# Dynamic convolution block with shared and top-two routed expert layers

A Trainium2 kernel in raw Bass, and a series of changes to it. Each change is traced through the code, then its result is given.

The `attention` part runs over two halves of the tokens, each in two phases of 16 steps. The first phase normalises, projects filter taps and forms unnormalised softmax weights in `probs`; the second multiplies masked weights `am` by block rows `xbd` into `pso`, turns the result through `ot` into `psb`, divides by the sums into `av`, normalises, adds the residual and computes router logits. Every engine passes its functions to `skewed`, which runs them at fixed offsets in a prologue, a `Fori` loop and an epilogue, with `q` choosing one of two buffers. Semaphores counted by `then_inc` and `wait_ge` order the engines, and initial `sem_inc` calls stand for buffers that start free. Later parts route tokens to their two best experts, run the shared and selected experts and combine them.

## The inputs

The reference program's inputs, by name, type and shape:

~~~text
L0_attn_x: float32 [4, 2048, 256]
L0_attn_w_lin: float32 [496, 256]
L0_ffn_gate_w: float32 [16, 256]
L0_ffn_w_gate_up: float32 [16, 256, 256]
L0_ffn_w_down: float32 [16, 128, 256]
L0_ffn_shared_w_gate: float32 [704, 256]
L0_ffn_shared_w_up: float32 [704, 256]
L0_ffn_shared_w_down: float32 [256, 704]
L0_ffn_shared_gate_w: float32 [1, 256]
~~~

## The kernel

This version passes the check below. Parts that the changes do not touch are left out, as marked.

~~~python
from contextlib import ExitStack
import concourse.bass as bass
from concourse import mybir
F32 = mybir.dt.float32
F32R = mybir.dt.float32r
U32 = mybir.dt.uint32
I32 = mybir.dt.int32
ALU = mybir.AluOpType
ACT = mybir.ActivationFunctionType
AX = mybir.AxisListType
P = 128
BATCH, SEQ, C = 4, 2048, 256
T = BATCH * SEQ
HEADS, KS, HC = 16, 31, 16
CC = C // P
J = 32
HALVES = 2
NB = T // J // HALVES
NBB = SEQ // J
HS, NG = 4, 4
SLOT_C = C // HS
MW = SLOT_C + HS
CB = 8
NCH = NB // CB
NT = T // P
FF, E, MF = 704, 16, 128
FT = 6
FL = FF - (FT - 1) * P
GW = 18
TOPK = 2
NBLK = T * TOPK // P + E - 1
SLOTS = (NBLK + 1) * P
SPARE = NBLK + 1 + E
PACK, PACK_BITS = 5, 4
EPS = 1e-5
CONSTS = 8 + 4 * HS
# ... lines 37 to 39 left out
def build_program(nc, x, wd, gw, wsh, wdn, we, out):
    first_d = nc.dram_tensor("first_stores", [32, P, 4], F32).ap()
    xn_d = nc.dram_tensor("xn_scratch", [BATCH, NBB + 1, J, C], F32).ap()
    yn_d = nc.dram_tensor("yn_scratch", [NT, P, C], F32).ap()
    ynt_d = nc.dram_tensor("ynt_scratch", [NT, P, CC, P], F32).ap()
    x2_d = nc.dram_tensor("x2_scratch", [NT, P, C], F32).ap()
    sh_d = nc.dram_tensor("shared_scratch", [NT // 2, P, C], F32).ap()
    xg_d = nc.dram_tensor("sorted_rows", [(SPARE + E) * P, C], F32).ap()
    yg_d = nc.dram_tensor("expert_rows", [SLOTS, C], F32).ap()
    with ExitStack() as ctx:
        def sb(name, shape, dt=F32):
            return ctx.enter_context(nc.sbuf_tensor(name, shape, dt))
# ... lines 52 to 61 left out
        pb = [ctx.enter_context(nc.psum_tensor(f"bank{i}", [P, 512], F32)) for i in range(8)]
        top = TopTwo(nc, logits, sb, ctx.enter_context(nc.semaphore("top_step")))
        attention(nc, x, wd, gw, first_d, xn_d, yn_d, ynt_d, x2_d, ident, ones, neg_half, eps, logits, top, pb)
        sems = {n: ctx.enter_context(nc.semaphore("sh_" + n)) for n in Shared.SEMS}
        yt = sb("yt", [P, 2, 4, CC, P])
        cleared = ctx.enter_context(nc.semaphore("cleared"))
# ... lines 68 to 71 left out
        with ExitStack() as inner:
            eh = inner.enter_context(nc.sbuf_tensor("eh", [P, E, 3 * C], F32R))
            el = inner.enter_context(nc.sbuf_tensor("el", [P, E, 3 * C], F32R))
# ... lines 75 to 77 left out
class TopTwo:
    EARLY = NT - 8
# ... lines 80 to 106 left out
def skewed(eng, count, *work):
    lead, lag = max(0, *(o for o, _ in work)), max(0, *(-o for o, _ in work))
    def step(i, q):
        for offset, f in work:
            if not isinstance(i, int) or 0 <= i + offset < count:
                f(i + offset, (q + offset) % 2)
    U = 4 if count - lead - lag >= 8 else 2
    turns = (count - lead - lag) // U
    for i in range(-lead, lag):
        step(i, i % 2)
    with eng.Fori(0, turns) as k:
        for u in range(U):
            step(k * U + (lag + u), (lag + u) % 2)
    for i in range(lag + U * turns, count + lag):
        step(i, i % 2)
def attention(nc, x, wd, gw, first_d, xn_d, yn_d, ynt_d, x2_d, ident, ones, neg_half, eps, logits, top, pb):
    x_blk = x.rearrange("(h u) (b j) c -> h (u b) j c", h=HALVES, j=J)
    x_nat = x.rearrange("a (n p) c -> (a n) p c", p=P)
    with ExitStack() as ctx:
        def sb(name, shape, dt=F32):
            return ctx.enter_context(nc.sbuf_tensor(name, shape, dt))
        def sem(name):
            return ctx.enter_context(nc.semaphore(name))
# ... lines 130 to 140 left out
        mx = sb("mx", [P, 2, 2, HEADS])
        ew = sb("ew", [P, 2, 2, NG, HS, J])
        probs = sb("probs", [P, NB, NG, J])
        xbd = sb("xbd", [P, 2, CB + 1, MW, NG])
        am = sb("am", [P, 2, NG, CB, 2, J])
        mask = sb("mask", [P, 2, J])
        ot = sb("ot", [P, 2, NG, CB * J])
        xr = sb("xr", [P, 2, 2, C])
        rs = sb("rs", [P, 2, HEADS])
        av = sb("av", [P, 2, 2, C])
        st2 = sb("st2", [P, 2, 2, 6])
        mv2 = sb("mv2", [P, 2, 4, 2])
        rstd2 = sb("rstd2", [P, 2, 4])
        shift2 = sb("shift2", [P, 2, 4])
        x2 = sb("x2", [P, 2, 2, C])
        st3 = sb("st3", [P, 2, 2, 6])
        yn = sb("yn", [P, 2, 2, C])
        ynt = sb("ynt", [P, 2, 2, CC, P])
        gws = sb("gws", [P, CC, GW])
        pick = sb("a_pick", [P, top.EARLY, E])
        rest = sb("a_rest", [P, top.EARLY, E])
        zero = sb("zero", [P, C])
        names = """ve_passed sp_passed w_in w_hi w_lo zeros consts gw_in padded
            x_in0 x_in1 st_ok mv_ok var_ok dev_ok norm_ok xn_ok xn_out0 xn_out1
            psx_full xth_ok xtl_ok psl_full mx_ok sub_ok exp_ok pse_full probs_ok
            xs_in0 xs_in1 am_ok am3_ok pso_full ot_ok psb_full rs_ok av_ok st2_ok mv2_ok var2_ok dev2_ok norm2_ok
            z_ok xr_in0 xr_in1 x2_ok st3_ok mv3_ok yn_ok psy_full ynt_ok psg_full lg_ok
            x2_out0 x2_out1 yn_out0 yn_out1 ynt_out0 ynt_out1""".split()
        s = {n: sem(n) for n in names}
        block = ctx.enter_context(nc.Block())
        psx, psl, pse = pb[0:2], (pb[2:4], pb[4:6]), pb[6:8]
        pso, psb, psy = (pb[0:2], pb[2:4]), pb[4:6], pb[6:8]
        NPR = J // 2
        xn_rows = xn_d.rearrange("a b j c -> (a b) j c")
        @block.sync
        def _(sp):
            sp.dma_start(wraw[:], wd).then_inc(s["w_in"], 16)
            sp.dma_start(gws[:], gw).then_inc(s["gw_in"], 16)
            sp.wait_ge(s["consts"], CONSTS)
            with sp.Fori(0, HALVES) as h:
                def load_x(i, q):
                    sp.wait_ge(s["xn_ok"], (h * NPR + i) * 2 + 2)
                    sp.dma_start(xt[:, q], x_blk[h, :, bass.ds(i * 2, 2), :]).then_inc(s[f"x_in{q}"], 16)
                def store_xn(i, q):
                    sp.wait_ge(s["xn_ok"], (h * NPR + i) * 2 + 6)
                    for u in range(2):
                        sp.dma_start(xn_d[h * 2 + u, 1:, bass.ds(i * 2, 2), :],
                                     xn[64 * u:64 * u + 64, q]).then_inc(s[f"xn_out{q}"], 16)
                skewed(sp, NPR, (4, load_x), (2, store_xn))
                sp.wait_ge(s["zeros"], 1)
                for u in range(2):
# ... lines 192 to 195 left out
                def load_xs(i, q):
                    n = h * NCH + i
                    sp.wait_ge(s["pso_full"], n + 1)
                    start = h * (2 * (NBB + 1)) + i * CB + i // (NCH // 2)
                    for k in range(HS):
                        sp.dma_start(xbd[32 * k:32 * k + 32, q, :, HC * k:HC * k + HC, :].rearrange("p b r g -> p b (r g)"),
                                     xn_rows[bass.ds(start, CB + 1), :, k * SLOT_C:(k + 1) * SLOT_C].rearrange("b j c -> j b c")
                                     ).then_inc(s[f"xs_in{q}"], 16)
                def load_xr(i, q):
# ... lines 205 to 215 left out
                def store_ynt(i, q):
                    n = h * NCH + i
                    sp.wait_ge(s["ynt_ok"], n * 2 + 2)
                    sp.dma_start(ynt_d[bass.ds(n * 2, 2)].rearrange("n p c t -> p n c t"), ynt[:, q]).then_inc(s[f"ynt_out{q}"], 16)
                skewed(sp, NCH, (2, load_xs), (0, load_xr), (-2, store_x2), (-4, store_yn), (-5, store_ynt))
            for q in range(2):
                for name in ("x2_out", "yn_out", "ynt_out"):
                    sp.wait_ge(s[f"{name}{q}"], HALVES * NCH * 8 + 16)
        @block.gpsimd
        def _(po):
# ... lines 226 to 230 left out
            nc.gpsimd.memset(xbd[:], 0.0).then_inc(s["consts"], 1)
            nc.gpsimd.memset(mask[:], 1.0).then_inc(s["consts"], 1)
            nc.gpsimd.iota(top.iota[:], pattern=[[-1, E]], base=E, channel_multiplier=0).then_inc(s["consts"], 1)
            po.wait_ge(s["zeros"], 1)
# ... lines 235 to 238 left out
            for k in range(HS):
                part = slice(32 * k, 32 * k + 32)
                po.wait_ge(s["consts"], done)
                nc.gpsimd.memset(xbd[part, :, :, SLOT_C + k:SLOT_C + k + 1, :], 1.0).then_inc(s["consts"], 1)
                nc.gpsimd.affine_select(out=mask[part, 0], in_=mask[part, 0], compare_op=ALU.is_ge, fill=0.0, base=-2,
                                        pattern=[[-1, J]], channel_multiplier=1).then_inc(s["consts"], 1)
                nc.gpsimd.affine_select(out=mask[part, 1], in_=mask[part, 1], compare_op=ALU.is_ge, fill=0.0, base=0,
                                        pattern=[[1, J]], channel_multiplier=-1).then_inc(s["consts"], 1)
                done += 3
                po.wait_ge(s["consts"], done)
                nc.gpsimd.affine_select(out=mask[part, 1], in_=mask[part, 1], compare_op=ALU.is_ge, fill=0.0, base=J - 2,
                                        pattern=[[-1, J]], channel_multiplier=1).then_inc(s["consts"], 1)
                done += 1
            po.wait_ge(s["consts"], CONSTS)
            def scales(n, q, mv_, rstd_, shift_, k, lo, hi):
                w = hi - lo
                nc.gpsimd.tensor_tensor(rstd_[:, q, lo:hi], mv_[:, q, lo:hi, 1], eps[:, 0:w], ALU.add).then_inc(s[f"var{k}_ok"], 1)
                nc.gpsimd.tensor_tensor(shift_[:, q, lo:hi], zero[:, 0:w], mv_[:, q, lo:hi, 0], ALU.subtract).then_inc(s[f"var{k}_ok"], 1)
                po.wait_ge(s[f"var{k}_ok"], n * 2 + 2)
                nc.gpsimd.tensor_tensor(rstd_[:, q, lo:hi], rstd_[:, q, lo:hi], neg_half[:, 0:w], ALU.pow).then_inc(s[f"dev{k}_ok"], 1)
                po.wait_ge(s[f"dev{k}_ok"], n + 1)
                nc.gpsimd.tensor_tensor(shift_[:, q, lo:hi], shift_[:, q, lo:hi], rstd_[:, q, lo:hi], ALU.mult).then_inc(s[f"norm{k}_ok"], 1)
            po.sem_inc(s["x2_ok"], 4)
            with po.Fori(0, HALVES) as h:
                def residual(i, q):
                    n = h * NCH + i
                    po.wait_ge(s[f"xr_in{q}"], (n - q) * 8 + 16)
                    po.wait_ge(s[f"x2_out{q}"], (n - q) * 8 + 16)
                    po.wait_ge(s["yn_ok"], n * 2 + 2)
                    for t in range(2):
                        po.wait_ge(s["z_ok"], n * 2 + t + 1)
                        nc.gpsimd.tensor_tensor(x2[:, q, t], av[:, q, t], xr[:, q, t], ALU.add).then_inc(s["x2_ok"], 1)
                def nothing(i, q):
                    pass
                def scales1(i, q):
                    n = h * NPR + i
                    po.wait_ge(s["mv_ok"], n * 2 + 2)
                    scales(n, q, mv, rstd, shift, "", 0, 2)
                def scales23(i, q):
                    fresh, old = not isinstance(i, int) or i < NCH, not isinstance(i, int) or i >= 2
                    if fresh:
                        po.wait_ge(s["mv2_ok"], (h * NCH + i) * 2 + 2)
                    if old:
                        po.wait_ge(s["mv3_ok"], (h * NCH + i - 2) * 2 + 2)
                    scales(h * (NCH + 2) + i, q, mv2, rstd2, shift2, 2, 0 if fresh else 2, 4 if old else 2)
                def masked_last(i, q):
                    n = h * NCH + i
                    po.wait_ge(s["probs_ok"], (h + 1) * J)
                    po.wait_ge(s["pso_full"], n + 1)
                    nc.gpsimd.tensor_tensor(
                        am[:, q, NG - 1],
                        probs[:, bass.ds(i * CB, CB), NG - 1, None, :].to_broadcast([P, CB, 2, J]),
                        mask[:, None].to_broadcast([P, CB, 2, J]), ALU.mult).then_inc(s["am3_ok"], 1)
                skewed(po, NPR, (3, scales1))
                skewed(po, NCH, (1, masked_last), (-2, residual), (-1, scales23), (-3, nothing))
                for i in range(2):
                    scales23(NCH + i, i)
        @block.vector
        def _(ve):
            for name, places in (("xtl_ok", 2), ("sub_ok", 4), ("av_ok", 2)):
                ve.sem_inc(s[name], places)
            ve.wait_ge(s["w_hi"], 1)
            nc.vector.tensor_tensor(wl[:], wraw[:], wh[:].bitcast(F32), ALU.subtract).then_inc(s["w_lo"], 1)
            with ve.Fori(0, HALVES) as h:
                def spread(i, q):
                    for u in range(2):
                        m = (h * NPR + i) * 2 + u
                        ve.wait_ge(s["psl_full"], m + 5)
                        nc.vector.tensor_reduce(mx[:, q, u], psl[q][u][:].rearrange("p (h r) -> p h r", r=J), AX.X, ALU.max
                                                ).then_inc(s["mx_ok"], 1)
                    for u in range(2):
                        m = (h * NPR + i) * 2 + u
                        ve.wait_ge(s["mx_ok"], m + 1)
                        ve.wait_ge(s["pse_full"], m + 1)
                        nc.vector.tensor_tensor(
                            ew[:, q, u].rearrange("p g k r -> p k g r"),
                            psl[q][u][:].rearrange("p (k g r) -> p k g r", k=HS, g=NG),
                            mx[:, q, u].rearrange("p (k g) -> p k g", k=HS)[:, :, :, None].to_broadcast([P, HS, NG, J]),
                            ALU.subtract).then_inc(s["sub_ok"], 1)
                def low(i, q):
                    for u in range(2):
                        ve.wait_ge(s["xth_ok"], (h * NPR + i) * 2 + u + 1)
                        nc.vector.tensor_tensor(xtl[:, q, u], psx[u][:, 0:C], xth[:, q, u].bitcast(F32),
                                                ALU.subtract).then_inc(s["xtl_ok"], 1)
                def moments(i, q):
                    n = h * NPR + i
                    ve.wait_ge(s[f"x_in{q}"], (n - q) * 8 + 16)
                    for u in range(2):
                        nc.vector.bn_stats(st[:, q, u], xt[:, q, u]).then_inc(s["st_ok"], 1)
                    for u in range(2):
                        wait_apart(ve, s["ve_passed"], s["st_ok"], n * 2 + u + 1)
                        nc.vector.bn_aggr(mv[:, q, u], st[:, q, u]).then_inc(s["mv_ok"], 1)
                skewed(ve, NPR, (-1, spread), (1, low), (3, moments))
                def masked(i, q):
                    n = h * NCH + i
                    ve.wait_ge(s["probs_ok"], (h + 1) * J)
                    ve.wait_ge(s["pso_full"], n + 1)
                    for g in range(NG - 1):
                        nc.vector.tensor_tensor(
                            am[:, q, g],
                            probs[:, bass.ds(i * CB, CB), g, None, :].to_broadcast([P, CB, 2, J]),
                            mask[:, None].to_broadcast([P, CB, 2, J]), ALU.mult).then_inc(s["am_ok"], 1)
                def divided(i, q):
                    for t in range(2):
                        m = (h * NCH + i) * 2 + t
                        pv = psb[t][:, 0:NG * MW].rearrange("p (g w) -> p g w", g=NG)
                        ve.wait_ge(s["psb_full"], m + 1)
                        nc.vector.reciprocal(rs[:, t].rearrange("p (k g) -> p g k", g=NG),
                                             pv[:, :, SLOT_C:MW]).then_inc(s["rs_ok"], 1)
                        ve.wait_ge(s["rs_ok"], m + 1)
                        nc.vector.tensor_tensor(
                            av[:, q, t].rearrange("p (k g r) -> p g k r", k=HS, g=NG),
                            pv[:, :, 0:SLOT_C].rearrange("p g (k r) -> p g k r", k=HS),
                            rs[:, t].rearrange("p (k g) -> p g k", g=NG)[:, :, :, None].to_broadcast([P, NG, HS, HC]),
                            ALU.mult).then_inc(s["av_ok"], 1)
                    for t in range(2):
                        m = (h * NCH + i) * 2 + t
                        ve.wait_ge(s["av_ok"], m + 3)
                        nc.vector.bn_stats(st2[:, q, t], av[:, q, t]).then_inc(s["st2_ok"], 1)
                    for t in range(2):
                        m = (h * NCH + i) * 2 + t
                        wait_apart(ve, s["ve_passed"], s["st2_ok"], m + 1)
                        nc.vector.bn_aggr(mv2[:, q, t], st2[:, q, t]).then_inc(s["mv2_ok"], 1)
                def moments3(i, q):
                    n = h * NCH + i
                    ve.wait_ge(s["norm2_ok"], h * (NCH + 2) + i + 1)
                    for t in range(2):
                        ve.wait_ge(s["x2_ok"], n * 2 + t + 5)
                        nc.vector.bn_stats(st3[:, q, t], x2[:, q, t]).then_inc(s["st3_ok"], 1)
                    for t in range(2):
                        wait_apart(ve, s["ve_passed"], s["st3_ok"], n * 2 + t + 1)
                        nc.vector.bn_aggr(mv2[:, q, 2 + t], st3[:, q, t]).then_inc(s["mv3_ok"], 1)
                skewed(ve, NCH, (1, masked), (-1, divided), (-2, moments3))
            ve.wait_ge(s["consts"], CONSTS)
            top.done(ve, nc.vector.tensor_copy(top.rev[:], top.iota[:]))
# ... lines 374 to 376 left out
        def _(act):
            act.preload_act_table(ACT.Exp)
            for name, places in (("xn_ok", 4), ("yn_ok", 4), ("lg_ok", 2)):
                act.sem_inc(s[name], places)
            act.wait_ge(s["w_in"], 16)
            nc.scalar.activation(wh[:], wraw[:], ACT.Copy).then_inc(s["w_hi"], 1)
# ... lines 383 to 385 left out
            with act.Fori(0, HALVES) as h:
                def normal(i, q):
# ... lines 388 to 390 left out
                    for u in range(2):
                        nc.scalar.activation(xn[:, q, u].rearrange("p (k r g) -> p k g r", k=HS, g=NG),
                                             xt[:, q, u].rearrange("p (k g r) -> p k g r", k=HS, g=NG), ACT.Identity, scale=rstd[:, q, u:u + 1],
                                             bias=shift[:, q, u:u + 1]).then_inc(s["xn_ok"], 1)
                def high(i, q):
# ... lines 396 to 400 left out
                def exps(i, q):
                    for u in range(2):
                        act.wait_ge(s["sub_ok"], (h * NPR + i) * 2 + u + 5)
                        nc.scalar.activation(ew[:, q, u], ew[:, q, u], ACT.Exp).then_inc(s["exp_ok"], 1)
                def keep(i, q):
                    for u in range(2):
                        act.wait_ge(s["pse_full"], (h * NPR + i) * 2 + u + 5)
                        nc.scalar.activation(probs[:, :, :, bass.ds(i * 2 + u, 1)].rearrange("p b g j -> p g b j"),
                                             pse[u][:].rearrange("p (g b j) -> p g b j", g=NG, j=1),
                                             ACT.Copy).then_inc(s["probs_ok"], 1)
                skewed(act, NPR, (-2, keep), (1, high), (-1, exps), (2, normal))
                def put_logits(i, q):
                    for t in range(2):
                        m = (h * NCH + i) * 2 + t
                        act.wait_ge(s["psg_full"], m + 1)
                        nc.scalar.activation(logits[:, bass.ds(m, 1), :], psy[t][:, None, C:C + GW], ACT.Copy).then_inc(s["lg_ok"], 1)
                def centred(i, q):
                    act.wait_ge(s["norm2_ok"], h * (NCH + 2) + i + 1)
                    for t in range(2):
                        nc.scalar.activation(av[:, q, t], av[:, q, t], ACT.Identity, scale=rstd2[:, q, t:t + 1],
                                             bias=shift2[:, q, t:t + 1]).then_inc(s["z_ok"], 1)
                def normal2(i, q):
                    n = h * NCH + i
                    act.wait_ge(s["norm2_ok"], h * (NCH + 2) + i + 3)
                    act.wait_ge(s[f"yn_out{q}"], (n - q) * 8 + 16)
                    for t in range(2):
# ... lines 427 to 435 left out
                def take(i, q):
                    n = h * NCH + i
                    for k in range(2):
                        act.wait_ge(s["pso_full"], n + 3)
                        nc.scalar.activation(ot[0:MW, q, 2 * k:2 * k + 2, :],
                                             pso[q][k][0:MW, :].rearrange("p (g t) -> p g t", g=2), ACT.Copy
                                             ).then_inc(s["ot_ok"], 1)
                skewed(act, NCH, (-6, put_logits), (-2, centred), (-4, normal2), (-5, turned), (0, take))
        @block.tensor
        def _(pe):
            pe.wait_ge(s["consts"], CONSTS)
            pe.wait_ge(s["w_lo"], 1)
            pe.wait_ge(s["gw_in"], 16)
            for name, places in (("psl_full", 4), ("pse_full", 4), ("pso_full", 2)):
                pe.sem_inc(s[name], places)
            with pe.Fori(0, HALVES) as h:
                def turn_x(i, q):
                    for u in range(2):
                        m = (h * NPR + i) * 2 + u
                        pe.wait_ge(s["xn_ok"], m + 5)
                        pe.wait_ge(s["xtl_ok"], m + 1)
                        for c in range(CC):
                            ins = nc.tensor.transpose(psx[u][:, c * P:(c + 1) * P], xn[:, q, u, c * P:(c + 1) * P], ident[:])
                        ins.then_inc(s["psx_full"], 1)
                def taps(i, q):
                    for u in range(2):
                        m = (h * NPR + i) * 2 + u
                        pe.wait_ge(s["xtl_ok"], m + 3)
                        pe.wait_ge(s["sub_ok"], m + 1)
                        k = 0
                        for c in range(CC):
                            for a, w in ((xth, wh), (xth, wl), (xtl, wh)):
                                ins = nc.tensor.matmul(psl[q][u][:], a[:, q, u, c * P:(c + 1) * P],
                                                       w[:, c, :, bass.ds(31 - (i * 2 + u), J)],
                                                       start=(k == 0), stop=(k == 5))
                                k += 1
                        ins.then_inc(s["psl_full"], 1)
                def turn_e(i, q):
                    for u in range(2):
                        pe.wait_ge(s["exp_ok"], (h * NPR + i) * 2 + u + 1)
                        for g in range(NG):
                            ins = nc.tensor.transpose(pse[u][:, g * P:(g + 1) * P],
                                                      ew[:, q, u, g].rearrange("p k r -> p (k r)"), ident[:])
                        ins.then_inc(s["pse_full"], 1)
                skewed(pe, NPR, (-2, turn_e), (1, turn_x), (0, taps))
                def products(i, q, k):
                    n = h * NCH + i
                    pe.wait_ge(s[f"xs_in{q}"], (n - q) * (8 * HS) + 16 * HS)
                    pe.wait_ge(s["am_ok"], (n + 1) * (NG - 1))
                    if k == 1:
                        pe.wait_ge(s["am3_ok"], n + 1)
                    for g in (2 * k, 2 * k + 1):
                        o = pso[q][k][0:MW, (g % 2) * CB * J:(g % 2 + 1) * CB * J]
                        mov = am[:, q, g].rearrange("p b s j -> p (b s j)")
                        for b in range(-1, CB):
                            lo, hi = max(b, 0) * J, min(b + 2, CB) * J
                            m0 = 64 * b + 32 if b >= 0 else 0
                            ins = nc.tensor.matmul(o[:, lo:hi], xbd[:, q, b + 1, :, g], mov[:, m0:m0 + hi - lo],
                                                   start=(g % 2 == 0 and b < 0), stop=(g % 2 == 1 and b == CB - 1),
                                                   skip_group_check=True)
                    if k == 1:
                        ins.then_inc(s["pso_full"], 1)
                def turn_out(i, q):
                    n = h * NCH + i
                    pe.wait_ge(s["ot_ok"], n * 2 + 2)
                    for t in range(2):
                        pe.wait_ge(s["av_ok"], n * 2 + t + 1)
                        for g in range(NG):
                            ins = nc.tensor.transpose(psb[t][:, g * MW:(g + 1) * MW], ot[0:MW, q, g, t * P:(t + 1) * P],
                                                      ident[0:MW, 0:MW])
                        ins.then_inc(s["psb_full"], 1)
                def turn_yn(i, q):
                    for t in range(2):
                        m = (h * NCH + i) * 2 + t
                        pe.wait_ge(s["yn_ok"], m + 5)
                        pe.wait_ge(s["lg_ok"], m + 1)
                        for c in range(CC):
                            ins = nc.tensor.transpose(psy[t][:, c * P:(c + 1) * P], yn[:, q, t, c * P:(c + 1) * P], ident[:])
                        ins.then_inc(s["psy_full"], 1)
                def router(i, q):
                    for t in range(2):
                        pe.wait_ge(s["ynt_ok"], (h * NCH + i) * 2 + t + 1)
                        for c in range(CC):
                            ins = nc.tensor.matmul(psy[t][:, C:C + GW], ynt[:, q, t, c], gws[:, c, :],
                                                   start=(c == 0), stop=(c == CC - 1))
                        ins.then_inc(s["psg_full"], 1)
                skewed(pe, NCH, (0, lambda i, q: products(i, q, 0)), (-1, turn_out), (-5, turn_yn),
                       (0, lambda i, q: products(i, q, 1)), (-5, router))
def routing(nc, logits, slots, share, shgate, block_expert, no_row, xg_d, cleared, sems, yt, ynt_d, ident, ones, wsh, wdn, split, top, pb):
    with ExitStack() as ctx:
        def sb(name, shape, dt=F32):
            return ctx.enter_context(nc.sbuf_tensor(name, shape, dt))
        def sem(name):
            return ctx.enter_context(nc.semaphore(name))
        NBK = NBLK + 1
        rev, best = top.rev, top.best
        pick = sb("pick", [P, NT - top.EARLY, E])
        rest = sb("rest", [P, NT - top.EARLY, E])
        hot = sb("hot", [P, TOPK, NT, E])
        below = sb("below", [P, P])
        below_r = sb("below_r", [P, P], F32R)
        ones_r = sb("ones_r", [P, P], F32R)
        NBT = -(-NBK // P)
# ... lines 539 to 572 left out
        def clear(eng, which):
            eng.wait_ge(s_clear, 2)
            rows = xg_d.rearrange("(b p) c -> b p c", p=P)
            for e in which:
                b = eng.value_load(clear_i[0:1, e:e + 1], min_val=0, max_val=SPARE + E - 1 if e < E else SPARE - E)
                n = 1 if e < E else E
                eng.dma_start(rows[bass.ds(b, n)].rearrange("b p c -> p b c"), no_row[:, None, :].to_broadcast([P, n, C])
                              ).then_inc(cleared, 16)
        @block.sync
        def _(sp):
            sp.dma_start(graw[:], wsh).then_inc(s_w_in, 16)
            sp.dma_start(draw[:], wdn).then_inc(s_w_in, 16)
            for n in range(2):
                load_turned(sp, sems, yt, ynt_d, n, n)
            clear(sp, range(E // 2))
        @block.gpsimd
        def _(po):
            nc.gpsimd.memset(no_row[:], 0.0).then_inc(s_clear, 1)
            nc.gpsimd.iota(blk_i[:], pattern=[[P, NBT]], base=0, channel_multiplier=1).then_inc(s_iota, 1)
            nc.gpsimd.memset(below[:], 1.0).then_inc(s_below, 1)
            nc.gpsimd.memset(ones_l[:], 1.0).then_inc(s_iota, 1)
            po.wait_ge(s_below, 1)
            nc.gpsimd.affine_select(out=below[:], in_=below[:], compare_op=ALU.is_gt, fill=0.0, base=0,
                                    pattern=[[1, P]], channel_multiplier=-1).then_inc(s_below, 1)
            po.wait_ge(s_split, 2)
            nc.gpsimd.tensor_tensor(gl[:], graw[:], gh[:].bitcast(F32), ALU.subtract)
            nc.gpsimd.tensor_tensor(dl[:], draw[:], dh[:].bitcast(F32), ALU.subtract)
        @block.scalar
        def _(act):
            act.preload_act_table(ACT.Exp)
            nc.scalar.activation(ones_r[:], ones[:], ACT.Copy)
            act.wait_ge(s_below, 2)
            nc.scalar.activation(below_r[:], below[:], ACT.Copy).then_inc(s_below, 1)
            act.wait_ge(s_gap, 1)
            nc.scalar.activation(gap[:], gap[:], ACT.Exp).then_inc(s_exp, 1)
            nc.scalar.activation(zs[:], logits[:, :, E], ACT.Exp, scale=-1.0).then_inc(s_exp, 1)
            act.wait_ge(s_w_in, 32)
            nc.scalar.activation(gh[:], graw[:], ACT.Copy).then_inc(s_split, 1)
            nc.scalar.activation(dh[:], draw[:], ACT.Copy).then_inc(s_split, 1)
            clear(act, range(E // 2, E + 1))
        @block.tensor
        def _(pe):
            pe.wait_ge(s_below, 3)
            pe.wait_ge(s_hot, 1)
            hb = both[:].rearrange("p t e -> p (t e)")
            for k in range(2):
                nc.tensor.matmul(pb[k][:], below_r[:], hb[:, 512 * k:512 * k + 512], start=True, stop=True).then_inc(s_sums, 1)
            for k in range(2):
                nc.tensor.matmul(pb[2 + k][:], ones_r[:], hb[:, 512 * k:512 * k + 512], start=True, stop=True).then_inc(s_sums, 1)
            pe.wait_ge(s_turn, 1)
            for k in range(NBT):
                ins = nc.tensor.matmul(pb[4][0:1, k * P:(k + 1) * P], bcol[:, k:k + 1], ident[:], start=True, stop=True)
            ins.then_inc(s_turn, 1)
        @block.vector
        def _(ve):
# ... lines 628 to 679 left out
            done(v.tensor_reduce(bcol[:], passed[:], AX.X, ALU.add))
            v.tensor_scalar(bcol[:], bcol[:], float(E - 1), None, ALU.min).then_inc(s_turn, 1)
            ve.wait_ge(s_turn, 2)
            done(v.tensor_copy(bexp[:, 0:NBK], pb[4][0:1, 0:NBK]))
# ... lines 684 to 689 left out
SHARED_CHUNKS = T // 512 // 2
# ... lines 691 to 694 left out
class Shared:
    SEMS = "yt_in0 yt_in1 yh_ok yl_ok gu_full sg_ok hf_ok hh_ok hl_ok dn_full so_ok".split()
    def __init__(self, ctx, nc, name, sems, base, split, yt, ynt_d, shgate, so, pb):
        def sb(n, shape, dt=F32):
            return ctx.enter_context(nc.sbuf_tensor(name + n, shape, dt))
# ... lines 700 to 746 left out
    def gated(self, ve, i, q, m):
        f, k = self.size(m), m % 2
        ve.wait_ge(self.s["sg_ok"], (self.base + i) * FT + m + 1)
        up = self.pb[2 * k + 1][:] if m < FT - 1 else self.pb[2 * k][FL:2 * FL, :]
        self.nc.vector.tensor_tensor(self.hf[0:f, k], self.sg[0:f, k], up, ALU.mult).then_inc(self.s["hf_ok"], 1)
    def hidden_low(self, ve, i, q, m):
        f, k, g = self.size(m), m % 2, (m + FT * q) % 4
# ... lines 754 to 770 left out
    def down(self, pe, i, q, m):
# ... lines 772 to 779 left out
        if m == FT - 1:
            ins.then_inc(self.s["dn_full"], 1)
    def products(self, pe):
        def chunk(i, q, first=False, last=False):
            if first:
                self.gate_up(pe, i, q, 0)
                self.gate_up(pe, i, q, 1)
            for m in range(FT):
                if m + 2 < FT:
                    self.gate_up(pe, i, q, m + 2)
                elif not last:
                    self.gate_up(pe, i + 1, 1 - q, m + 2 - FT)
                self.down(pe, i, q, m)
        self.chunks(pe, chunk)
def shared_and_scatter(nc, sems, we, split, eh, el, yt, ynt_d, yn_d, xg_d, first_d, slots, shgate, sh_d, cleared, pb):
    with ExitStack() as ctx:
        EPC = E // SHARED_CHUNKS
        TPC = NT // SHARED_CHUNKS
        eraw = ctx.enter_context(nc.sbuf_tensor("eraw", [P, EPC, 3 * C], F32))
        yr = ctx.enter_context(nc.sbuf_tensor("yr", [P, TPC // 2, 2, C], F32))
        sl = ctx.enter_context(nc.sbuf_tensor("sl", [P, 2, TPC // 2, 2, TOPK], U32))
        names = "passed e_in0 e_in1 e_hi e_lo yr_in0 yr_in1 yr_in2 yr_in3 sl_ok sc_out0 sc_out1 sc_out2 sc_out3 so_out".split()
        s = {n: ctx.enter_context(nc.semaphore("s_" + n)) for n in names}
        so = ctx.enter_context(nc.sbuf_tensor("sso", [P, 4, C], F32))
# ... lines 804 to 827 left out
        def _(po):
            po.wait_ge(cleared, 16 * (E + 1))
            with po.Fori(0, SHARED_CHUNKS // 2) as h:
                for q in range(2):
                    i = h * 2 + q
                    for t in range(TPC // 2):
                        po.wait_ge(s["sl_ok"], i * (TPC // 2) + t + 1)
                        wait_apart(po, s["passed"], s[f"yr_in{t}"], i * 16 + 16)
                        for u in range(2):
                            for k in range(TOPK):
                                nc.gpsimd.indirect_dma_start(
                                    out=xg_d, out_offset=bass.IndirectOffsetOnAxis(ap=sl[:, q, t, u, k:k + 1], axis=0),
                                    in_=yr[:, t, u], in_offset=None).then_inc(s[f"sc_out{t}"], 16)
            for t in range(TPC // 2):
                po.wait_ge(s[f"sc_out{t}"], SHARED_CHUNKS * 64)
        @block.scalar
        def _(act):
            act.preload_act_table(ACT.Silu)
            def chunk(i, q, first=False, last=False):
                if first:
                    sh.split_high(act, i, q)
                for m in range(FT):
                    sh.silu(act, i, q, m)
                    if m == 1 and not first:
                        act.wait_ge(s["so_out"], (i - 1) * 16 + 16)
                        sh.leave(act, i - 1, 1 - q)
                    if m == 2 and not last:
                        sh.split_high(act, i + 1, 1 - q)
                    if m in (3, 4):
                        act.wait_ge(s[f"e_in{m - 3}"], i * 16 + 16)
                        nc.scalar.activation(eh[:, bass.ds(i * EPC + m - 3, 1)], eraw[:, m - 3:m - 2], ACT.Copy).then_inc(s["e_hi"], 1)
                if last:
                    act.wait_ge(s["so_out"], i * 16 + 16)
                    sh.leave(act, i, q)
            sh.chunks(act, chunk)
# ... lines 863 to 891 left out
        def _(pe):
            sh.products(pe)
def experts(nc, sems, eh, el, yt, ynt_d, first_d, xg_d, yg_d, ident, ones, block_expert, pb):
    NBK = NBLK + 1
    with ExitStack() as ctx:
        def sb(name, shape, dt=F32):
            return ctx.enter_context(nc.sbuf_tensor(name, shape, dt))
        def sem(name):
            return ctx.enter_context(nc.semaphore(name))
        R = 8
# ... lines 902 to 915 left out
        AHEAD = R - 2
        FROM = 1
        TO = FROM + (NBK - AHEAD - FROM) // R * R
        def steps(eng, step, enter=None):
            for n in range(-2, FROM):
                step(n, n % R)
# ... lines 922 to 935 left out
        def _(sp):
            def load(b, r):
                sp.wait_ge(s["x_full"], b + 1)
                sp.dma_start(xg[:, r], xg_d[bass.ds(b * P, P)] if not isinstance(b, int) else xg_d[b * P:b * P + P]
                             ).then_inc(xg_in[r], 16)
            def store(b, r):
                sp.wait_ge(s["yo_ok"], b + 3)
                sp.dma_start(yg_d[bass.ds(b * P, P)] if not isinstance(b, int) else yg_d[b * P:b * P + P], yo[:, r]
                             ).then_inc(yo_out[r], 16)
            for b in range(AHEAD - 2):
                load(b, b)
            for k in range(R):
                sp.dma_start(first_d[17 + k], ones[:, 0:4]).then_inc(yo_out[k], 16)
            for q in range(2):
                load_turned(sp, sems, yt, ynt_d, SHARED_CHUNKS + q, q)
            steps(sp, lambda n, r: parts(n, r, (AHEAD, load), (-1, store)))
            for k in range(R):
                sp.wait_ge(yo_out[k], 16 + NBK // R * 16)
# ... lines 954 to 1000 left out
        def _(act):
            act.preload_act_table(ACT.Silu)
            def x_high(b, r):
                act.wait_ge(s["x_full"], b + 1 + R)
                nc.scalar.activation(xh[:, r % 2], px[r % 2][:, 0:C], ACT.Copy).then_inc(s["xh_ok"], 1)
            def silu(b, r):
                act.wait_ge(s["gu_full"], b + 1)
                nc.scalar.activation(sg[:, r % 2], pg[r % 2][:, 0:MF], ACT.Silu).then_inc(s["sg_ok"], 1)
            def h_high(b, r):
                act.wait_ge(s["ht_full"], b + 1)
                nc.scalar.activation(hh[:, r % 2], ph[r % 2][:, 0:P], ACT.Copy).then_inc(s["hh_ok"], 1)
            steps(act, lambda n, r: parts(n, r, (2, x_high), (1, silu), (0, h_high)))
        @block.vector
        def _(ve):
            for name in ("xl_ok", "hm_ok", "hl_ok", "yo_ok"):
                ve.sem_inc(s[name], 2)
            def x_low(b, r):
                ve.wait_ge(s["xh_ok"], b + 1)
                nc.vector.tensor_tensor(xl[:, r % 2], px[r % 2][:, 0:C], xh[:, r % 2].bitcast(F32), ALU.subtract).then_inc(s["xl_ok"], 1)
            def gated(b, r):
                ve.wait_ge(s["sg_ok"], b + 1)
                nc.vector.tensor_tensor(hm[:, r % 2], sg[:, r % 2], pg[r % 2][:, MF:2 * MF], ALU.mult).then_inc(s["hm_ok"], 1)
            def h_low(b, r):
                ve.wait_ge(s["hh_ok"], b + 1)
                nc.vector.tensor_tensor(hl[:, r % 2], ph[r % 2][:, 0:P], hh[:, r % 2].bitcast(F32), ALU.subtract).then_inc(s["hl_ok"], 1)
            def leave(b, r):
                ve.wait_ge(s["y_full"], b + 1)
                ve.wait_ge(yo_out[r], (b - r) * (16 // R) + 16)
                nc.vector.tensor_copy(yo[:, r], py[r % 2][:, 0:C]).then_inc(s["yo_ok"], 1)
            steps(ve, lambda n, r: parts(n, r, (2, x_low), (1, gated), (0, h_low), (-1, leave)))
def shared_and_combine(nc, sems, split, yt, first_d, ynt_d, x2_d, yg_d, sh_d, ones, neg_half, eps, slots, share, shgate, out, pb):
    out_t = out.rearrange("a (n p) c -> (a n) p c", p=P)
    G = 4
    with ExitStack() as ctx:
        def sb(name, shape, dt=F32):
            return ctx.enter_context(nc.sbuf_tensor(name, shape, dt))
# ... lines 1037 to 1050 left out
        s = {n: ctx.enter_context(nc.semaphore("c_" + n)) for n in names}
# ... lines 1052 to 1081 left out
        def _(po):
            nc.gpsimd.memset(zero[:], 0.0).then_inc(s["zeros"], 1)
            po.wait_ge(s["zeros"], 1)
            def gather(v, i):
                wait_apart(po, s["passed"], s[f"sl_ok{v}"], i + 1)
                for k in range(G):
                    for j in range(TOPK):
                        nc.gpsimd.indirect_dma_start(out=y[:, v, k, j], out_offset=None, in_=yg_d,
                                                     in_offset=bass.IndirectOffsetOnAxis(ap=sl[:, v, k, j:j + 1], axis=0)
                                                     ).then_inc(s[f"y_in{v}"], 16)
            def scales(v, i):
                po.wait_ge(s[f"mv_ok{v}"], i * G + G)
                for k in range(0, G, 2):
                    nc.gpsimd.tensor_tensor(rstd[:, v, k:k + 2], mv[:, v, k:k + 2, 1], eps[:, 0:2], ALU.add).then_inc(s[f"var_ok{v}"], 1)
                nc.gpsimd.tensor_tensor(shift[:, v], zero[:], mv[:, v, :, 0], ALU.subtract).then_inc(s[f"var_ok{v}"], 1)
                po.wait_ge(s[f"var_ok{v}"], i * 3 + 3)
                for k in range(0, G, 2):
                    nc.gpsimd.tensor_tensor(rstd[:, v, k:k + 2], rstd[:, v, k:k + 2], neg_half[:, 0:2], ALU.pow).then_inc(s[f"dev_ok{v}"], 1)
                po.wait_ge(s[f"dev_ok{v}"], i * 2 + 2)
                nc.gpsimd.tensor_tensor(shift[:, v], shift[:, v], rstd[:, v], ALU.mult).then_inc(s[f"norm_ok{v}"], 1)
            gather(0, 0)
            gather(1, 0)
            with po.Fori(0, SHARED_CHUNKS - 1) as i:
                scales(0, i)
                gather(0, i + 1)
                scales(1, i)
                gather(1, i + 1)
            scales(0, SHARED_CHUNKS - 1)
            scales(1, SHARED_CHUNKS - 1)
# ... lines 1111 to 1137 left out
        def _(ve):
# ... lines 1139 to 1142 left out
            def sums(v, i, tiles):
# ... lines 1144 to 1149 left out
                for k, m, c in each():
# ... lines 1151 to 1153 left out
                    nc.vector.scalar_tensor_tensor(ff[:, v, k:k + 1], y[:, v, k, 0:1], share[:, bass.ds(m, 1), 0],
                                                   (so if v else kept)[:, k:k + 1], ALU.mult, ALU.add).then_inc(s[f"s1_ok{v}"], 1)
                for k, m, c in each():
                    ve.wait_ge(s[f"s1_ok{v}"], c + 1)
                    nc.vector.scalar_tensor_tensor(ff[:, v, k], y[:, v, k, 1], share[:, bass.ds(m, 1), 1], ff[:, v, k],
                                                   ALU.mult, ALU.add).then_inc(s[f"s2_ok{v}"], 1)
                for k, m, c in each():
                    ve.wait_ge(s[f"s2_ok{v}"], c + 1)
# ... lines 1162 to 1209 left out
        def _(pe):
            sh.products(pe)
# ... lines 1212 to 1228 left out
def kernel(**inputs):
# ... lines 1230 to 1234 left out
    args = [nc.dram_tensor(n, a.shape, mybir.dt.from_np(a.dtype), kind="ExternalInput").ap() for n, a in arrays.items()]
    out = nc.dram_tensor("out", (BATCH, SEQ, C), F32, kind="ExternalOutput").ap()
# ... lines 1237 to 1240 left out
~~~

## The check

Each version is built for the chip and then run in the instruction-level simulator with its race detector on. The run must end, and the outputs must be finite and agree with the reference within bounds. A version can fail by a data race (a PSUM bank conflict among them), a semaphore race, a deadlock, NaN or inf, wrong values, a read of memory that it has not written, or a refusal by the build. The simulator fills memory that was never written with NaN and refuses most reads of bytes that still belong to an earlier tile.

## Change 1, to the kernel above

~~~diff
--- before.py
+++ after.py
@@ -163,7 +163,7 @@
         names = """ve_passed sp_passed w_in w_hi w_lo zeros consts gw_in padded
             x_in0 x_in1 st_ok mv_ok var_ok dev_ok norm_ok xn_ok xn_out0 xn_out1
             psx_full xth_ok xtl_ok psl_full mx_ok sub_ok exp_ok pse_full probs_ok
-            xs_in0 xs_in1 am_ok am3_ok pso_full ot_ok psb_full rs_ok av_ok st2_ok mv2_ok var2_ok dev2_ok norm2_ok
+            xs_in0 xs_in1 am_ok pso_full ot_ok psb_full rs_ok av_ok st2_ok mv2_ok var2_ok dev2_ok norm2_ok
             z_ok xr_in0 xr_in1 x2_ok st3_ok mv3_ok yn_ok psy_full ynt_ok psg_full lg_ok
             x2_out0 x2_out1 yn_out0 yn_out1 ynt_out0 ynt_out1""".split()
         s = {n: sem(n) for n in names}
@@ -281,16 +281,8 @@
                     if old:
                         po.wait_ge(s["mv3_ok"], (h * NCH + i - 2) * 2 + 2)
                     scales(h * (NCH + 2) + i, q, mv2, rstd2, shift2, 2, 0 if fresh else 2, 4 if old else 2)
-                def masked_last(i, q):
-                    n = h * NCH + i
-                    po.wait_ge(s["probs_ok"], (h + 1) * J)
-                    po.wait_ge(s["pso_full"], n + 1)
-                    nc.gpsimd.tensor_tensor(
-                        am[:, q, NG - 1],
-                        probs[:, bass.ds(i * CB, CB), NG - 1, None, :].to_broadcast([P, CB, 2, J]),
-                        mask[:, None].to_broadcast([P, CB, 2, J]), ALU.mult).then_inc(s["am3_ok"], 1)
                 skewed(po, NPR, (3, scales1))
-                skewed(po, NCH, (1, masked_last), (-2, residual), (-1, scales23), (-3, nothing))
+                skewed(po, NCH, (-2, residual), (-1, scales23), (-3, nothing))
                 for i in range(2):
                     scales23(NCH + i, i)
         @block.vector
@@ -333,7 +325,7 @@
                     n = h * NCH + i
                     ve.wait_ge(s["probs_ok"], (h + 1) * J)
                     ve.wait_ge(s["pso_full"], n + 1)
-                    for g in range(NG - 1):
+                    for g in range(NG):
                         nc.vector.tensor_tensor(
                             am[:, q, g],
                             probs[:, bass.ds(i * CB, CB), g, None, :].to_broadcast([P, CB, 2, J]),
@@ -481,9 +473,7 @@
                 def products(i, q, k):
                     n = h * NCH + i
                     pe.wait_ge(s[f"xs_in{q}"], (n - q) * (8 * HS) + 16 * HS)
-                    pe.wait_ge(s["am_ok"], (n + 1) * (NG - 1))
-                    if k == 1:
-                        pe.wait_ge(s["am3_ok"], n + 1)
+                    pe.wait_ge(s["am_ok"], (n + 1) * NG)
                     for g in (2 * k, 2 * k + 1):
                         o = pso[q][k][0:MW, (g % 2) * CB * J:(g % 2 + 1) * CB * J]
                         mov = am[:, q, g].rearrange("p b s j -> p (b s j)")
~~~

The change moves the last group's masked product from `masked_last` on GpSimd into `masked` on the Vector engine, drops `am3_ok`, and makes `products` wait for `NG` increments of `am_ok` per chunk. Two things are to be checked: whether the `am_ok` wait in `products` covers every write of `am[:, q]` that it reads, and whether `skewed` on GpSimd runs `residual` and `scales23` correctly without a lead.

`masked` now loops over `range(NG)`, so a chunk raises `am_ok` four times, each increment attached to the write of one `am[:, q, g]`. Both calls of `products` wait for `(n + 1) * NG`: 4 for chunk 0, 8 for chunk 1. The Trainium skill's PSUM page calls VectorE's queue strict FIFO, so that count includes all four groups. `masked` itself waits for `pso_full` at `n + 1`; that semaphore starts at 2, so chunk `n - 2`, the last reader of `am[:, q]`, is done. The first place holds.

On GpSimd the offsets -2, -1 and -3 give lead 0 and lag 3. Thirteen steps remain, so `U` is 4 with 3 turns: steps 0 to 2, a loop over 3 to 14, then 15 to 18. `residual` and `scales23` each receive 0 to 15 once, with matching parity. The loop's first `scales23` index is 2, where `old` is rightly true. `residual(n)` needs `scales23(n)`, and `scales23(n)` needs `residual(n - 2)` through `moments3`; each stands one step earlier, so no circle forms.

Verdict: it passes the check.

Result: the version passed the check.

## Change 2, to the kernel above

~~~diff
--- before.py
+++ after.py
@@ -295,7 +295,7 @@
                     scales23(NCH + i, i)
         @block.vector
         def _(ve):
-            for name, places in (("xtl_ok", 2), ("sub_ok", 4), ("av_ok", 2)):
+            for name, places in (("xtl_ok", 2), ("sub_ok", 4), ("av_ok", 4)):
                 ve.sem_inc(s[name], places)
             ve.wait_ge(s["w_hi"], 1)
             nc.vector.tensor_tensor(wl[:], wraw[:], wh[:].bitcast(F32), ALU.subtract).then_inc(s["w_lo"], 1)
@@ -333,7 +333,7 @@
                     n = h * NCH + i
                     ve.wait_ge(s["probs_ok"], (h + 1) * J)
                     ve.wait_ge(s["pso_full"], n + 1)
-                    for g in range(NG - 1):
+                    for g in range(NG):
                         nc.vector.tensor_tensor(
                             am[:, q, g],
                             probs[:, bass.ds(i * CB, CB), g, None, :].to_broadcast([P, CB, 2, J]),
~~~

The change raises the initial increment of `av_ok` from 2 to 4 and lets `masked` loop over all `NG` groups, while `masked_last` and the waits in `products` stay. Two things are to be checked: whether the writes of `am[:, q, NG - 1]` are ordered and `am_ok` counts what `products` expects, and whether the `av_ok` waits in `divided` and `turn_out` cover the accesses they guard.

`masked(0)` on the Vector engine and `masked_last(0)` on GpSimd both have offset 1 and run in step -1. Both wait for `probs_ok` at 32 and `pso_full` at 1, and with `range(NG)` both now write `am[:, 0, 3]`. One raises `am_ok`, the other `am3_ok`, and neither engine waits for either, so the two writes are unordered.

`am_ok` now rises by 4 per chunk, while `products` waits for `(n + 1) * (NG - 1)`. Chunk 3 asks for 12, which chunks 0 to 2 already supply. The two unordered writes carry equal values, but this shortfall lets the Tensor engine multiply masked weights not yet written.

For `av_ok`, `bn_stats` on tile 1 asks for `m + 3`, which is 4, and the start of 4 meets it before any write of `av`. `turn_out` for chunk 1, tile 0 asks for 3, so it need not wait for `divided(0)` to read `psb[0]`. Both places fail, but `divided(0)` stands behind `masked(0)`, `masked(1)` and `masked(2)` on the Vector queue. The race on `am` in chunk 0 is met first.

Verdict: it fails with a data race.

Result: the version failed with a data race.

~~~text
RaceCondition: Single-core race (core 0)
WRITE(am) without proper synchronization with prior op WRITE(am) which is Pool instruction #95, but this WRITE is only synchronized with Pool instructions through #94.
Prior Instruction I-1208 :  PL TensorTensor wait:S[pso_full]>=R[Pool_tmp_1080] out=[dt.float32@am_set+1536:[[4096, 128], [1, 512]]] in=[dt.float32@probs_set+96:[[16384, 128], [128, 8], [0, 2], [1, 32]], dt.float32@mask_set:[[64, 128], [0, 8], [1, 64]]] op=AluOpType.mult  update:S[am3_ok]++1
Current Instruction I-2049 : DVE TensorTensor out=[dt.float32@am_set+1536:[[4096, 128], [1, 512]]] in=[dt.float32@probs_set+96:[[16384, 128], [128, 8], [0, 2], [1, 32]], dt.float32@mask_set:[[64, 128], [0, 8], [1, 64]]] op=AluOpType.mult  update:S[am_ok]++1
~~~

## Change 3, to the kernel above

~~~diff
--- before.py
+++ after.py
@@ -341,8 +341,8 @@
                 def divided(i, q):
                     for t in range(2):
                         m = (h * NCH + i) * 2 + t
-                        pv = psb[t][:, 0:NG * MW].rearrange("p (g w) -> p g w", g=NG)
-                        ve.wait_ge(s["psb_full"], m + 1)
+                        pv = pso[q][t][:, 0:NG * MW].rearrange("p (g w) -> p g w", g=NG)
+                        ve.wait_ge(s["pso_full"], h * NCH + i + 3)
                         nc.vector.reciprocal(rs[:, t].rearrange("p (k g) -> p g k", g=NG),
                                              pv[:, :, SLOT_C:MW]).then_inc(s["rs_ok"], 1)
                         ve.wait_ge(s["rs_ok"], m + 1)
~~~

The change makes `divided` read `pso[q][t]` in place of `psb[t]` and wait on `pso_full` in place of `psb_full`. Two things are to be checked: whether `products` rewrites `pso[q]` only after `divided` has finished reading it, and whether `pso[q][t]` holds written values on all `P` partitions in the token and group layout that `pv` assumes.

`pso[0]` is banks 0 and 1, written by `products` for chunks 0, 2 and so on. Chunk 2's matmuls need `masked(2)`, which the Vector engine issues before `divided(0)`, and follow `turn_out(0)`, whose `av_ok` waits of 1 and 2 are met by the initial 2. None of these waits for `divided(0)` to finish reading, so the rewrite of bank 0 is unordered.

`products` puts `MW`, 68, channel and sum rows on partitions 0 to 67, with `k` choosing a pair of groups and 256 token columns per group. `pv` assumes tokens on 128 partitions and four groups of 68 columns, so the values would be wrong too.

A second reader meets them earlier. `take` on the Scalar engine copies `pso[q][k][0:MW, :]` after `pso_full` reaches `n + 3`, the same count that now releases `divided`. For chunk 0 both need 3, and no semaphore orders one read against the other. Bank 0 is open to both engines at once, and the Trainium skill's PSUM page counts two reads of one bank and quadrant as a collision. That lies in chunk 0, ahead of chunk 2's rewrite and the output comparison.

Verdict: it fails with a data race.

Result: the version failed with a data race.

~~~text
PsumBankConflict: PSUM bank conflict (core 0): Activation READ(bank0) and the earlier DVE READ(bank0) both use PSUM bank 0, partitions 0-31, and nothing orders them: the earlier instruction is DVE instruction #171 and engine Activation is only synchronized with DVE instructions through #164. Two engines may not access one 2048-byte PSUM bank within the same 32-partition quadrant at the same time, reads included and whether or not their bytes overlap (here partitions 0-127 on DVE and 0-67 on Activation): the bank is one single-ported RAM per partition and the hardware does not arbitrate. On trn2 the NEFF runs to completion and NRT reports TRAINIUM_NC_ERROR_TYPE_PSUM_COLLISION (NRT_EXEC_COMPLETED_WITH_ERR, code 1004), a colliding read can return corrupted data and a colliding Activation or DVE write is mostly dropped; measured for every pairing of a PE write, an Activation read or write and a DVE read or write in one block, clean across quadrants and across banks. Order the two with a semaphore wait, or put them on different banks. (neuron-cc's scheduler fences such pairs, in a pass concourse does not run; Tile serializes the accesses to each PSUM bank.)
[cut]
~~~
